# A change to a kernel

A Trainium2 kernel in raw Bass. Each change is traced through the code before it is run; then its result is given, and at the end why.

## The inputs

From the reference program:

~~~python
kernel_name = 'mk_recurrent_d2_jaxref_r8_15bdc5'
~~~

The reference program's inputs, by name, type and shape:

~~~text
L0_attn_x: float32 [2, 1024, 256]
L0_attn_time_maa_x: float32 [1, 1, 256]
L0_attn_time_maa_w: float32 [1, 1, 256]
L0_attn_time_maa_k: float32 [1, 1, 256]
L0_attn_time_maa_v: float32 [1, 1, 256]
L0_attn_time_maa_r: float32 [1, 1, 256]
L0_attn_time_maa_g: float32 [1, 1, 256]
L0_attn_time_maa_w1: float32 [256, 160]
L0_attn_time_maa_w2: float32 [5, 32, 256]
L0_attn_time_decay: float32 [1, 1, 256]
L0_attn_time_decay_w1: float32 [256, 64]
L0_attn_time_decay_w2: float32 [64, 256]
L0_attn_time_faaaa: float32 [4, 64]
L0_attn_W_r: float32 [256, 256]
L0_attn_W_k: float32 [256, 256]
L0_attn_W_v: float32 [256, 256]
L0_attn_W_g: float32 [256, 256]
L0_attn_W_o: float32 [256, 256]
L0_attn_ln_gamma: float32 [256]
L0_attn_ln_beta: float32 [256]
L0_ffn_w_gate: float32 [256, 1024]
L0_ffn_w_up: float32 [256, 1024]
L0_ffn_w_down: float32 [1024, 256]
L1_attn_w_in: float32 [1024, 256]
L1_attn_w_param: float32 [1032, 256]
L1_attn_w_out: float32 [256, 512]
L1_ffn_w_gate: float32 [1024, 256]
L1_ffn_w_up: float32 [1024, 256]
L1_ffn_w_down: float32 [256, 1024]
~~~

## The kernel

This version passes the check below. Parts that the changes do not touch are left out, as marked.

~~~python
from contextlib import ExitStack
import concourse.bass as bass
from concourse import mybir
F32 = mybir.dt.float32
BF16 = mybir.dt.bfloat16
I8 = mybir.dt.int8
ALU = mybir.AluOpType
ACT = mybir.ActivationFunctionType
AX = mybir.AxisListType
P = 128
TOKENS, BATCH, C = 2048, 2, 256
T = 256
NT = TOKENS // T
NQ = T // P
CH = C // P
HEADS, HD = 4, 64
DMIX, NMIX, DDEC = 32, 5, 64
HID = 1024
# ... lines 19 to 28 left out
VEC = {n: i for i, n in enumerate(["maa_x", "maa_w", "maa_k", "maa_v", "maa_r", "maa_g", "decay", "bonus", "gamma", "beta"])}
FEAT = {"w": 0, "k": 1, "v": 2, "r": 3, "g": 4}
FILLS = [["xT", "mix_w", "dw", "k", "L0", "k0T", "p3g", "F0"],
         ["p0g", "mix_k", "p1g", "mix_g", "L1", "kv", "p3u", "yT"],
         ["p0u", "mix_r", "p1u", "r", "g", "p2g", "Y0", "s0"],
         ["a", "mix_v", "w", "v", "p2u", "Y1"],
         ["xT1", "csum", "C1", "bt0", "sc1", "ys1", "n1u", "n3u"],
         ["dt", "B0", "res0", "bt1", "sc3", "n0g", "n2g", "s1"],
         ["X0", "B1", "res1", "sc0", "st", "n0u", "n2u", "F1"],
         ["X1", "C0", "csT", "sc2", "ys0", "n1g", "n3g"]]
BANKS = len(FILLS)
RING = BANKS // 2
BANK = {n: b for b, names in enumerate(FILLS) for n in names}
NTH = {n: i + 1 for names in FILLS for i, n in enumerate(names)}
PER = [len(names) for names in FILLS]
LAST_FILLS = ["xT1", "dt", "X0", "X1", "csum", "B0", "B1", "C0", "C1", "n0g", "n0u", "n1g", "n1u", "res0", "res1",
# ... lines 45 to 54 stand in the diff
class Tile:
    def __init__(self, reg, off=0, first=False, last=False):
        self.reg, self.off, self.first, self.last = reg, off, first, last
    def count(self, per, n):
        return n + per * self.off if self.reg is None else self.reg * per + (n + per * self.off)
    def place(self, name):
        if self.last:
            i = LAST_FILLS.index(name)
            return i % BANKS, FILLED_BEFORE[i % BANKS] + i // BANKS + 1
        if self.first:
            return FIRST[name]
        b = BANK[name]
        return b, self.count(PER[b], NTH[name] + EXTRA[b])
    def at(self):
        return self.off if self.reg is None else self.reg + self.off
    def next(self):
        return Tile(self.reg, self.off + 1)
def build_block(nc, A):
    with ExitStack() as ctx:
        def sb(name, shape, dt=F32):
            return ctx.enter_context(nc.sbuf_tensor(name, shape, dt))
        def sem(name):
            return ctx.enter_context(nc.semaphore(name))
        W = {n: sb("sb_" + n, list(A[n].shape)) for n in A
             if n not in ("x", "out", "cs_dram", "x_dram", "w_mix2b", "w_dec2")}
        low = sb("sb_mix2b_dec2", [P, C])
        W["w_mix2b"], W["w_dec2"] = low[0:DMIX, :], low[DDEC:P, :]
        vec = W["vecs"]
# ... lines 83 to 85 left out
        before = sb("before", [P, P])
        head_reset = sb("head_reset", [P, NQ * SH])
        keep = sb("keep", [P, NT + 1])
        half_neg = sb("half_neg", [P, 8])
# ... lines 90 to 112 left out
        head_var = sb("head_var", [P, NQ * HEADS])
# ... lines 114 to 130 left out
        cs_col = sb("cs_col", [P, NQ * SCH])
        to_end = sb("to_end", [P, NQ * SCH])
        chunk_dec = sb("chunk_dec", [P, SCH])
        sp = [sb(f"sp{i}", [P, NQ * SH]) for i in range(4)]
        S1 = sb("S1", [P, SCH, SD])
        gate = sb("gate", [P, SH // 2, T])
        thB = [sb(f"thB{i}", [P, 512]) for i in range(2)]
        thFB = sb("thFB", [P, NQ * C])
        hidB = sb("hidB", [P, 8, T])
        Xnat = gate[:, :, :].rearrange("p a b -> p (a b)").rearrange("p (q n) -> p q n", q=NQ)
        Brow, Xrow = (hidB[:, 4 * i:4 * i + 4, :].rearrange("p a b -> p (a b)").rearrange(
            "p (q c d) -> p q c d", q=NQ, c=SCH) for i in range(2))
        xn1 = habs[:, 0:2, :]
        psum = ctx.enter_context(nc.psum_tensor("psum", [P, BANKS, 512], F32))
        def ps(t, name):
            return psum[:, t.place(name)[0], :]
# ... lines 147 to 153 stand in the diff
        pool_step = sem("pool_step")
        act_step = sem("act_step")
        dve_step = sem("dve_step")
        passed = sem("passed")
        carry_ready = sem("carry_ready")
        xn_ready = sem("xn_ready")
        xn1_ready = sem("xn1_ready")
        xxx_ready = sem("xxx_ready")
        a_ready = sem("a_ready")
        mix_ready = sem("mix_ready")
        g_tanh = sem("g_tanh")
        lev_ready = sem("lev_ready")
        lev_done = sem("lev_done")
        lev_taken = sem("lev_taken")
        sums_ready = sem("sums_ready")
# ... lines 169 to 220 left out
        def wait_freed(eng, t, name):
            b, n = t.place(name)
            eng.wait_ge(freed[b], n + 1)
        def free(ins, t, name):
            ins.then_inc(freed[t.place(name)[0]], 1)
        def flat(t):
            return t[:, :, :].rearrange("p a b -> p (a b)")
        def block_decay(s):
            return dec[:, BLOCKS[s]:BLOCKS[s] + CH * T // s]
        cs_dram, x_dram = A["cs_dram"], A["x_dram"]
        def rounds(eng, one):
            one(Tile(None, 0, first=True), None)
            with eng.Fori(1, NT) as it:
                one(Tile(it), Tile(it, -1))
            one(None, Tile(None, NT - 1, last=True))
        @block.sync
        def _(sp_):
            def load(names, group):
# ... lines 239 to 244 stand in the diff
                sp_.wait_ge(s, value)
                sp_.sem_inc(passed, 1)
            def one(a, b, last=False):
                if a:
                    wait(xn_ready, a.count(1, 1))
                    sp_.dma_start(X[:, :, :], tokens("x", a.at() * T if last else a.next().at() * T)).then_inc(x_loaded, 16)
                    wait(x1_saved, a.count(1, 1))
                    if b:
                        wait(xn1_ready, b.count(1, 1))
                    sp_.dma_start(x1[:, :, :], tokens("x", a.at() * T)).then_inc(x1_loaded, 16)
                if b:
                    wait_freed(sp_, b, "X1")
                    sp_.sem_inc(passed, 1)
                    wait(X_rows, b.count(16, 16))
                    sp_.dma_start(x_dram.rearrange("(q p n) -> p q n", q=NQ, p=P), Xnat).then_inc(X_stored, 16)
                    wait_freed(sp_, b, "csum")
                    sp_.sem_inc(passed, 1)
                    wait(cs_loaded, b.count(64, 16))
                    sp_.dma_start(cs_dram.rearrange("(q p h) -> p q h", q=NQ, p=P), cs_nat[:, :, :]).then_inc(cs_stored, 16)
                    wait(cs_stored, b.count(16, 32))
                    sp_.dma_start(cs16[:, :], cs_dram.rearrange("(c p) -> c p", p=P)).then_inc(cs_loaded, 16)
                    sp_.dma_start(flat(cs_row), cs_dram.partition_broadcast(P)).then_inc(cs_loaded, 16)
                    n = SEQ_T * SH
                    for q in range(NQ):
                        sp_.dma_start(cs_half[64 * q:64 * q + 64, :],
                                      cs_dram[q * n:(q + 1) * n].partition_broadcast(64)).then_inc(cs_loaded, 16)
                    wait(X_stored, b.count(16, 32))
                    sp_.dma_start(Xrow.rearrange("p q c d -> p (q c) d"),
                                  x_dram.rearrange("(c p d) -> p c d", p=P, d=SD)).then_inc(X_rows, 16)
                    wait(out_ready, b.count(1, 2))
                    sp_.dma_start(tokens("out", b.at() * T), thFB[:, :].rearrange("p (q c) -> p q c", q=NQ)).then_inc(
                        out_stored, 16)
            for s in (X_rows, X_stored, cs_stored, cs_loaded, out_stored):
                sp_.sem_inc(s, 16)
            for s in (x1_saved, out_ready):
# ... lines 280 to 292 stand in the diff
            one(None, Tile(None, NT - 1, last=True))
            sp_.wait_ge(out_stored, 16 * (NT + 1))
        @block.gpsimd
        def _(pool):
            steps = Steps(pool, pool_step)
            def did(ins):
                steps.did(ins)
                steps.after()
            g = nc.gpsimd
            did(g.memset(ident[:, :], 0.0))
            did(g.affine_select(out=ident[:, :], in_=ident[:, :], compare_op=ALU.not_equal, fill=1.0, base=0,
                                pattern=[[-1, P]], channel_multiplier=1))
            did(g.memset(half_neg[:, :], -0.5))
            g.memset(rstd[:, :], 1.0).then_inc(const_ready, 1)
            def rsqrt(count, out=rstd, var=var_eps, n=NQ):
                pool.wait_ge(var_ready, count)
                g.tensor_tensor(out[:, :], var[:, :], half_neg[:, 0:n], ALU.pow).then_inc(rstd_ready, 1)
            pool.wait_ge(const_ready, 2)
# ... lines 311 to 336 left out
            def one(a, b):
                if b:
                    pool.wait_ge(cs_loaded, b.count(64, 80))
                    pool.sem_inc(passed, 1)
                    g.affine_select(out=cs_row[:, :, :], in_=cs_row[:, :, :], compare_op=ALU.is_ge, fill=NEG, base=0,
                                    pattern=[[0, NQ * SCH], [1, P]], channel_multiplier=-1).then_inc(cs_masked, 1)
                if a:
                    rsqrt(a.count(3, 2))
                if b:
                    pool.wait_ge(cs_half_exp, b.count(1, 1))
                    wait_freed(pool, b, "C1")
                    g.tensor_tensor(cs_half[:, :], cs_half[:, :], BC[:, 1, :, :].rearrange("p t h -> p (t h)"),
                                    ALU.mult).then_inc(Cdec_ready, 1)
                if a:
                    rsqrt(a.count(3, 3), head_rstd, head_var, NQ * HEADS)
                    rsqrt(a.count(3, 4))
                steps.restart()
            rounds(pool, one)
        @block.scalar
        def _(act):
            steps = Steps(act, act_step)
            a_ = nc.scalar
            def ffn_tanh(t, name, buf, ready, made=None):
# ... lines 360 to 362 left out
                a_.activation(buf[:, :], ps(t, name + "g")[:, :], ACT.Tanh, scale=0.5).then_inc(ready, 1)
            def ffn_abs(t, n):
                wait_freed(act, t, f"p{n}u")
                if n >= 2:
                    act.wait_ge(beats_ready, t.count(1, 1))
                i = 2 * (n % 2)
                a_.activation(habs[:, i:i + 2, :], hid[:, 2 * n:2 * n + 2, :], ACT.Abs).then_inc(abs_ready, 1)
            def copy(t, dst, name, parts):
                wait_filled(act, t, name)
                free(a_.activation(dst, ps(t, name)[:, :].rearrange("p (h t) -> p h t", h=parts), ACT.Identity), t, name)
            def bc(t, name, which, pair):
                wait_filled(act, t, name)
                src = ps(t, name)[:, :].rearrange("p (m s t) -> p m s t", m=2, s=NQ)
                for par in range(2):
                    for s in range(NQ):
                        cols = BC[64 * s:64 * s + 64, which, :, :].rearrange("p t (m e) -> p e m t", e=2)
                        ins = a_.activation(cols[:, par, 2 * pair:2 * pair + 2, :],
                                            src[64 * par:64 * par + 64, :, s, :], ACT.Identity)
                free(ins, t, name)
            def x_copy(t, q):
                act.wait_ge(X_stored, t.count(16, 16))
                wait_filled(act, t, f"X{q}")
                free(a_.activation(Xnat[:, q, :], ps(t, f"X{q}")[:, :], ACT.Identity), t, f"X{q}")
            def xnT_copy(t):
                wait_filled(act, t, "xT")
                free(a_.activation(xnT[:, :, 1:T + 1], ps(t, "xT")[:, :].rearrange("p (h t) -> p h t", h=CH),
                                   ACT.Identity), t, "xT")
            def one(a, b):
                def res_tanhs(n):
                    wait_filled(act, b, f"res{n}")
                    a_.activation(gate[:, 2 * n:2 * n + 2, :].rearrange("p a b -> p (a b)"), ps(b, f"res{n}")[:, :],
                                  ACT.Tanh, scale=0.5).then_inc(res_tanh, 1)
                def L_exps(s):
                    act.wait_ge(cs_masked, b.count(1, 1))
                    for n in range(s * SCH, (s + 1) * SCH):
                        ins = a_.activation(cs_row[:, n, :], cs_row[:, n, :], ACT.Exp, bias=cs_col[:, n:n + 1])
                    ins.then_inc(L_exp, 1)
                def rank_tanh():
                    wait_filled(act, a, "a")
                    a_.activation(aT[:, :], ps(a, "a")[:, 0:T], ACT.Tanh).then_inc(a_ready, 1)
                    free(a_.activation(aT4, ps(a, "a")[0:DMIX, T:2 * T], ACT.Tanh), a, "a")
                def x1_kept():
                    act.wait_ge(x1_ready, b.count(1, 1))
                    act.wait_ge(out_ready, b.count(1, 1))
                    a_.activation(flat(x1_prev), flat(x1), ACT.Identity).then_inc(x1_saved, 1)
                def softplus():
                    wait_filled(act, b, "dt")
                    steps.did(a_.activation(sp[0][:, :], ps(b, "dt")[:, 0:NQ * SH], ACT.Abs))
                    steps.after()
                    steps.did(a_.activation(sp[1][:, :], sp[0][:, :], ACT.Exp, scale=-1.0))
                    steps.after()
                    a_.activation(sp[2][:, :], sp[1][:, :], ACT.Ln, bias=1.0).then_inc(soft_ready, 1)
                def decay_tanh():
                    wait_filled(act, a, "dw")
                    free(a_.activation(decT, ps(a, "dw")[DDEC:P, 0:T], ACT.Tanh), a, "dw")
                def decay_exp():
                    wait_filled(act, a, "w")
                    for h in range(CH):
                        ins = a_.activation(dec[:, h * T:(h + 1) * T], ps(a, "w")[:, h * T:(h + 1) * T], ACT.Exp,
                                            bias=vec[:, 2 * VEC["decay"] + h:2 * VEC["decay"] + h + 1])
                    free(ins, a, "w")
                def block_decays():
                    act.wait_ge(sums_ready, a.count(1, 1))
                    a_.activation(dec[:, :], dec[:, :], ACT.Exp, scale=-1.0).then_inc(dec_ready, 1)
                def receptances():
                    wait_filled(act, a, "r")
                    a_.activation(flat(rT), ps(a, "r")[:, :], ACT.Identity)
                    for h in range(CH):
                        u0 = 2 * VEC["bonus"] + h
                        ins = a_.activation(rU[:, h, :], ps(a, "r")[:, h * T:(h + 1) * T], ACT.Identity,
                                            scale=vec[:, u0:u0 + 1])
                    free(ins, a, "r")
                def gate_tanh():
                    wait_filled(act, a, "g")
                    a_.activation(flat(gT), ps(a, "g")[:, :], ACT.Tanh, scale=0.5).then_inc(g_tanh, 1)
                def sums_exp():
                    act.wait_ge(cs_loaded, b.count(64, 80))
                    steps.did(a_.activation(chunk_dec[:, :], cs_half[:, :].rearrange("p (c w) -> p c w", w=P)[:, :, P - 1],
                                            ACT.Exp))
                    steps.after()
                    a_.activation(cs_half[:, :], cs_half[:, :], ACT.Exp).then_inc(cs_half_exp, 1)
                def others():
                    wait_filled(act, a, "L0")
                    wait_filled(act, a, "L1")
                    for e in range(2):
                        free(a_.activation(other[:, e, :, :].rearrange("p g x -> p (g x)"), lev_pair[0:64, e, 0:CH * NQ * 64],
                                           ACT.Identity), a, f"L{e}")
                def end_exp():
                    act.wait_ge(end_arg, b.count(1, 1))
                    a_.activation(to_end[:, :], to_end[:, :], ACT.Exp).then_inc(to_end_ready, 1)
                def squares():
                    act.wait_ge(yc_ready, a.count(1, 1))
                    a_.activation(flat(ysq), flat(yc), ACT.Square).then_inc(ysq_ready, 1)
                def ffn_tanh_0():
                    wait_filled(act, a, "F0")
                    a_.activation(thF[:, :], ps(a, "F0")[:, :], ACT.Tanh, scale=0.25).then_inc(thF_ready, 1)
                def out_scaled():
                    wait_filled(act, a, "yT")
                    for h in range(CH):
                        g0, b0 = 2 * VEC["gamma"] + h, 2 * VEC["beta"] + h
                        ins = a_.activation(ynT[:, h, :], ps(a, "yT")[:, h * T:(h + 1) * T], ACT.Identity,
                                            scale=vec[:, g0:g0 + 1], bias=vec[:, b0:b0 + 1])
                    free(ins, a, "yT")
# ... lines 466 to 468 left out
                def ffn_tanh_1():
                    act.wait_ge(out_stored, b.count(16, 16))
                    wait_filled(act, b, "F1")
                    a_.activation(thFB[:, :], ps(b, "F1")[:, :], ACT.Tanh, scale=0.25).then_inc(thFB_ready, 1)
                if a and b:
# ... lines 474 to 479 left out
                    ffn_abs(a, 0)
# ... lines 481 to 485 left out
                    ffn_abs(a, 1)
                    block_decays()
                    receptances()
# ... lines 489 to 493 left out
                    gate_tanh()
# ... lines 495 to 505 left out
                    copy(a, y[:, :, :], "Y0", NQ)
                    ffn_abs(a, 2)
                    ffn_abs(a, 3)
                    ffn_tanh(b, "n0", thB[0], thB_ready)
                    squares()
                    ffn_tanh(b, "n1", thB[1], thB_ready)
                    ffn_tanh_0()
                    out_scaled()
                    ffn_tanh(b, "n2", thB[0], thB_ready, "n0")
                    ffn_tanh(b, "n3", thB[1], thB_ready, "n1")
                    next_copied()
                    ffn_tanh_1()
                elif a:
                    rank_tanh()
                    ffn_tanh(a, "p0", th[0], th_ready)
                    decay_tanh()
                    ffn_tanh(a, "p1", th[1], th_ready)
                    ffn_abs(a, 0)
                    decay_exp()
                    copy(a, kT[:, :, :], "k", CH)
                    block_decays()
# ... lines 527 to 539 stand in the diff
                    out_scaled()
                    next_copied()
                else:
                    copy(b, xn1T[:, :, :], "xT1", CH)
                    x1_kept()
                    softplus()
                    x_copy(b, 0)
                    x_copy(b, 1)
                    bc(b, "B0", 0, 0)
                    bc(b, "B1", 0, 1)
                    bc(b, "C0", 1, 0)
                    bc(b, "C1", 1, 1)
                    ffn_tanh(b, "n0", thB[0], thB_ready)
                    ffn_tanh(b, "n1", thB[1], thB_ready)
                    act.wait_ge(X_stored, b.count(16, 32))
                    res_tanhs(0)
                    res_tanhs(1)
                    sums_exp()
                    end_exp()
                    L_exps(0)
                    L_exps(1)
                    ffn_tanh(b, "n2", thB[0], thB_ready, "n0")
# ... lines 562 to 569 stand in the diff
        def _(dve):
            steps = Steps(dve, dve_step)
            did, after = steps.did, steps.after
            d = nc.vector
            for t in (flat(xnT), own[:, :, :, :].rearrange("p a b c -> p (a b c)"), S[:, :, :, :].rearrange("p a b c -> p (a b c)")):
                did(d.memset(t, 0.0))
            for t in (head_reset[:, :], keep[:, :]):
                did(d.memset(t, 1.0))
            after()
            for t in (head_reset[:, :].rearrange("p (a b) -> p a b", b=SH)[:, :, 0:1],
                      keep[:, 0:NT].rearrange("p (a b) -> p a b", b=NT // BATCH)[:, :, 0:1]):
                did(d.memset(t, 0.0))
            after()
            dve.sem_inc(const_ready, 1)
            def norm_stats(src):
                for q in range(NQ):
# ... lines 586 to 600 left out
            dve.wait_ge(const_ready, 2)
# ... lines 602 to 604 left out
            dve.wait_ge(loads["vecs"], 16)
# ... lines 606 to 616 left out
            def hidden_p(t, n):
                hidden(t, f"p{n}", n, th[n % 2], th_ready, hid)
            def hidden_n(t, n):
                hidden(t, f"n{n}", n, thB[n % 2], thB_ready, hid if t.last else hidB)
            def mix_scaled(t, f):
                wait_filled(dve, t, "mix_" + f)
                for h in range(CH):
                    ins = d.scalar_tensor_tensor(out=mixed[f][:, h, :], in0=ps(t, "mix_" + f)[:, h * T:(h + 1) * T],
                                                 scalar=vcol("maa_" + f, h), in1=dxT[:, h, :],
                                                 op0=ALU.add, op1=ALU.mult)
                    if h == 0:
                        did(ins)
                free(ins, t, "mix_" + f)
            def mix_add(t, f):
                wait_freed(dve, t, "mix_" + f)
                d.tensor_tensor(mixed[f][:, :, :], mixed[f][:, :, :], xnT[:, :, 1:T + 1],
                                ALU.add).then_inc(mix_ready, 1)
# ... lines 634 to 658 left out
            def level_step(t, n):
                dve.wait_ge(lev_done, t.count(6, n + 1))
                if n == 0:
                    dve.sem_inc(passed, 1)
                    taken = did(d.copy_predicated(own[:, :, :, :].rearrange("p e g x -> p e (g x)"),
                                                  same[:, :].rearrange("p (e x) -> p e x", e=2), lev_pair[:, :, 0:256]))
                for ins in level_update(t, LEVELS[n]):
                    did(ins)
                if n == 0:
                    after(taken)
                level_take(n, 256 if n == 0 else 0).then_inc(lev_ready, 1)
            def last_update(t):
                wait_filled(dve, t, "L0")
                wait_filled(dve, t, "L1")
# ... lines 673 to 675 left out
            def sparse_compare(t, m, i):
                if i == 0:
                    dve.wait_ge(abs_ready, t.count(4, 2 * m + 2))
                first, count = (0, 3, 5)[i], 3 - i
                did(d.tensor_tensor(beats[:, first:first + count, :], habs[:, i:i + 1, :].to_broadcast([P, count, T]),
# ... lines 681 to 686 left out
            def sparse_sums():
                did(d.tensor_tensor(wins[:, 0:2, :], b3[:, :, 0, :], b3[:, :, 1, :], ALU.add))
                did(d.tensor_tensor(wins[:, 2:4, :], beats[:, 1:3, :], beats[:, 3:5, :], ALU.add))
# ... lines 690 to 694 left out
            def sparse_count():
                sparse_sums()
# ... lines 697 to 706 left out
            def differences(t):
                wait_freed(dve, t, "xT")
# ... lines 709 to 716 left out
            def one(a, b):
# ... lines 718 to 724 left out
                def next_stats():
                    dve.wait_ge(x_loaded, a.count(16, 32))
                    norm_stats(X)
# ... lines 728 to 731 left out
                def gate_0():
                    dve.wait_ge(g_tanh, a.count(1, 1))
                    free(d.scalar_tensor_tensor(out=flat(gT), in0=flat(gT), scalar=1.0, in1=ps(a, "g")[:, :],
                                                op0=ALU.add, op1=ALU.mult), a, "g")
                def states_0():
                    wait_filled(dve, a, "kv")
                    kv = ps(a, "kv")[:, :].rearrange("p (q h c) -> p q h c", q=NQ, h=CH)
                    for q in range(NQ):
                        if q:
                            after()
                        for h in range(CH):
                            whole = BLOCKS[128] + h * NQ + q
                            for par in range(2):
                                r, cols = slice(64 * par, 64 * par + 64), slice(64 * par, 64 * par + 64)
                                ins = d.scalar_tensor_tensor(out=S[r, q + 1, h, cols], in0=S[r, q, h, cols],
                                                             scalar=dec[r, whole:whole + 1], in1=kv[r, q, h, cols],
# ... lines 748 to 750 left out
                    free(ins, a, "kv")
                y3, yc3, ysq3 = (flat(t).rearrange("p (n d) -> p n d", d=HD) for t in (y, yc, ysq))
                def centred():
                    wait_freed(dve, a, "Y0")
                    wait_filled(dve, a, "Y1")
                    free(d.tensor_tensor(flat(y), flat(y), ps(a, "Y1"), ALU.add), a, "Y1")
                    wait_freed(dve, a, "Y1")
# ... lines 758 to 763 left out
                def variances():
# ... lines 765 to 767 left out
                    d.tensor_scalar(head_var[:, :], gsum[:, :], 1.0 / HD, GN_EPS, ALU.mult, ALU.add).then_inc(var_ready, 1)
# ... lines 769 to 776 left out
                def out_gated():
                    wait_freed(dve, a, "yT")
                    d.tensor_tensor(flat(ygT), flat(ynT), flat(gT), ALU.mult).then_inc(yg_ready, 1)
                def residual_0():
                    wait_filled(dve, a, "s0")
                    wait_freed(dve, a, "F0")
                    free(d.tensor_tensor(thF[:, :], thF[:, :], ps(a, "s0")[:, :], ALU.mult), a, "s0")
                    wait_freed(dve, a, "s0")
# ... lines 785 to 858 left out
                if a and b:
                    state_kept()
                    hidden_p(a, 0)
                    mix_scaled(a, "w")
                    mix_add(a, "w")
                    mix_scaled(a, "k")
                    prefixes()
                    mix_scaled(a, "r")
                    mix_add(a, "k")
                    mix_scaled(a, "v")
                    mix_add(a, "r")
                    hidden_p(a, 1)
                    sums()
                    mix_add(a, "v")
                    decay_sums(a)
                    mix_scaled(a, "g")
                    mix_add(a, "g")
                    dve.wait_ge(dec_ready, a.count(1, 1))
                    level_step(a, 0)
                    next_stats()
                    level_step(a, 1)
                    sparse_compare(a, 0, 0)
                    level_step(a, 2)
                    sparse_compare(a, 0, 1)
                    sparse_compare(a, 0, 2)
                    level_step(a, 3)
                    sparse_sums()
                    level_step(a, 4)
                    sparse_rest()
                    level_step(a, 5)
                    gate_0()
# ... lines 890 to 894 left out
                    hidden_p(a, 2)
# ... lines 896 to 898 left out
                    hidden_p(a, 3)
# ... lines 900 to 903 left out
                    gated_1()
                    sparse_select(1)
                    centred()
                    hidden_n(b, 0)
                    variances()
                    hidden_n(b, 1)
                    out_normed()
                    next_normed()
                    ffn_gate_0()
                    out_gated()
                    hidden_n(b, 2)
                    residual_0()
                    hidden_n(b, 3)
                    normed_1()
                    differences(a.next())
# ... lines 919 to 937 stand in the diff
                    sparse_compare(a, 0, 0)
                    level_step(a, 1)
# ... lines 940 to 961 stand in the diff
                    ffn_gate_0()
                    out_gated()
                    residual_0()
                    differences(a.next())
                    normed_1()
                else:
                    prefixes()
                    sums()
                    hidden_n(b, 0)
                    hidden_n(b, 1)
                    res_gate(0)
                    res_gate(1)
                    end_args()
                    B_decayed()
                    decayed_scores(0)
# ... lines 977 to 983 left out
            differences(Tile(None, 0, first=True))
            rounds(dve, one)
        @block.tensor
        def _(pe):
# ... lines 988 to 1004 left out
            def packed(n, width):
                return lambda h, c, w: W[n][:, h * width + c:h * width + c + w]
            def halves_of(t):
                return lambda h: t[:, h, :]
            def hidden_pair(t, name, w, pair, x):
                weights_first(t, name, packed(w, HID), CH, [2 * pair * P, (2 * pair + 1) * P], x)
            def project_p(t, n, suffix):
                hidden_pair(t, f"p{n}{suffix}", {"g": "f_gate", "u": "f_up"}[suffix], n, lambda h: xnT[:, h, 1:T + 1])
            def ffn_p(t, n):
                project_p(t, n, "g")
                project_p(t, n, "u")
# ... lines 1016 to 1018 left out
            def ffn_down(t, name, w, units):
                project(t, name, [(q * C, P, [units[:, m, q * P:(q + 1) * P] for m in range(8)],
                                   [W[w][:, m * C:(m + 1) * C] for m in range(8)]) for q in range(NQ)])
# ... lines 1022 to 1031 left out
            def mix_four(t):
                for f in "wkrv":
                    open_bank(t, "mix_" + f)
                for h in range(CH):
                    for f in "wkrv":
                        r = slice(32 * FEAT[f], 32 * FEAT[f] + 32)
                        ins = t_.matmul(ps(t, "mix_" + f)[:, h * T:(h + 1) * T], W["w_mix2a"][r, h * P:(h + 1) * P],
# ... lines 1039 to 1041 left out
            def mix_g(t):
                project(t, "mix_g", [(h * T, P, [W["w_mix2b"][:, h * P:(h + 1) * P]], [aT4]) for h in range(CH)])
            def proj(t, f):
                i = "rkvgo".index(f)
                weights_first(t, f, lambda h, c, w: W["w_rkvgo"][:, i * 2 * C + h * C + c:i * 2 * C + h * C + c + w],
# ... lines 1047 to 1058 left out
            def level_first(t):
                open_bank(t, "L0")
                open_bank(t, "L1")
# ... lines 1062 to 1079 left out
            def y_products(t):
                open_bank(t, "Y0")
                open_bank(t, "Y1")
                for q in range(NQ):
                    for h in range(CH):
                        n = q * C + h * P
                        t_.matmul(ps(t, "Y1")[:, n:n + P], rT[:, h, q * P:(q + 1) * P], S[:, q, h, :],
                                  start=(n == 0), stop=False, skip_group_check=True)
                lo, hi = slice(0, 64), slice(64, P)
                for q in range(NQ):
                    for hd in range(HEADS):
                        e, g, c = hd % 2, (hd // 2) * NQ + q, slice(hd * HD, hd * HD + HD)
                        out = slice(q * C + hd * HD, q * C + hd * HD + HD)
                        t_.matmul(ps(t, "Y0")[lo, out], own[lo, e, g, :], v[lo, q, c], start=True, stop=True,
                                  skip_group_check=True)
                        last_1 = t_.matmul(ps(t, "Y1")[hi, out], own[hi, e, g, :], v[hi, q, c], start=False, stop=True,
                                           skip_group_check=True)
                        last_0 = t_.matmul(ps(t, "Y0")[hi, out], other[:, e, g, :], v[lo, q, c], start=True, stop=True,
                                           skip_group_check=True)
                close_bank(last_0, t, "Y0")
                close_bank(last_1, t, "Y1")
            def tokens_first(w, width, q, col):
                return (col, P, [xn1T[:, h, q * P:(q + 1) * P] for h in range(CH)],
                        [W[w][:, h * width:(h + 1) * width] for h in range(CH)])
# ... lines 1104 to 1136 left out
                            r = half_rows(s)
                            cd = cs_half[r, c * P:(c + 1) * P].rearrange("p (n e) -> p e n", e=2)
                            ins[s] = t_.matmul(y_out(t, s, c, par), S1[r, c, :], cd[:, par, :], start=False, stop=True,
                                               skip_group_check=True)
                for s in range(NQ):
                    close_bank(ins[s], t, f"ys{s}")
            def loaded(first, group, count):
                if first:
                    pe.wait_ge(loads[group], 16 * count)
            def one(a, b):
                first_a, first_b = not b, a and b and (a.reg is not None)
                def rank_mix():
                    pe.wait_ge(xxx_ready, a.count(1, 1))
                    loaded(first_a, "mix", 3)
                    w1 = packed("w_mix1", NMIX * DMIX)
                    project(a, "a", [(0, P, [w1(h, 0, P) for h in range(CH)], [xxxT[:, h, :] for h in range(CH)]),
# ... lines 1153 to 1159 stand in the diff
                    mix_four(a)
                def decay_in():
                    loaded(first_a, "proj", 3)
                    pe.wait_ge(mix_ready, a.count(5, 1))
                    project(a, "dw", [(0, DDEC, [W["w_dec1"][:, h * DDEC:(h + 1) * DDEC] for h in range(CH)],
                                       [mixed["w"][:, h, :] for h in range(CH)])], first_row=DDEC)
                def decay_out():
                    wait_freed(pe, a, "dw")
                    project(a, "w", [(h * T, P, [W["w_dec2"][:, h * P:(h + 1) * P]], [decT]) for h in range(CH)])
# ... lines 1169 to 1177 stand in the diff
                    pe.wait_ge(mix_ready, a.count(5, 4))
                    project(a, "v", [(q * C, P, [mixed["v"][:, h, q * P:(q + 1) * P] for h in range(CH)],
                                      [W["w_rkvgo"][:, 4 * C + h * C:4 * C + (h + 1) * C] for h in range(CH)])
                                     for q in range(NQ)])
                def gate_in():
                    pe.wait_ge(mix_ready, a.count(5, 5))
                    proj(a, "g")
                def first_levels():
                    wait_freed(pe, a, "k")
                    wait_freed(pe, a, "r")
                    level_first(a)
                def keys_turned():
                    pe.wait_ge(k0_ready, a.count(1, 1))
                    open_bank(a, "k0T")
                    for q in range(NQ):
                        for h in range(CH):
# ... lines 1194 to 1196 left out
                def chunk_states():
# ... lines 1198 to 1200 left out
                    project(a, "kv", [(q * C + h * P, P, [k0n[:, q, h * P:(h + 1) * P]], [v[:, q, h * P:(h + 1) * P]])
                                      for q in range(NQ) for h in range(CH)])
                def outputs():
                    wait_freed(pe, a, "kv")
                    wait_freed(pe, a, "L0")
                    wait_freed(pe, a, "L1")
                    pe.wait_ge(q0_ready, a.count(1, 1))
                    y_products(a)
                def down_0():
                    loaded(first_a, "down0", 1)
                    pe.wait_ge(sparse_ready, a.count(2, 2))
                    ffn_down(a, "F0", "f_down", hid)
                def out_turned():
                    pe.wait_ge(yn_ready, a.count(1, 1))
                    transposes(a, "yT", y)
                def out_0():
                    pe.wait_ge(yg_ready, a.count(1, 1))
                    project(a, "s0", [(q * C, P, [ygT[:, h, q * P:(q + 1) * P] for h in range(CH)],
                                       [W["w_rkvgo"][:, 8 * C + h * C:8 * C + (h + 1) * C] for h in range(CH)])
                                      for q in range(NQ)])
                def next_turned():
                    pe.wait_ge(xn_ready, a.count(1, 2))
                    transposes(a.next(), "xT", xn)
# ... lines 1224 to 1226 left out
                def steps_and_X0():
                    loaded(first_b, "ssd", 6)
# ... lines 1229 to 1271 left out
                def across():
# ... lines 1273 to 1276 left out
                    loaded(first_b, "ffn1", 3)
                def out_1():
                    wait_freed(pe, b, "ys0")
                    wait_freed(pe, b, "ys1")
                    project(b, "s1", [(q * C, P, [gate[:, m, q * P:(q + 1) * P] for m in range(SH // 2)],
                                       [W["w_sout"][:, m * C:(m + 1) * C] for m in range(SH // 2)])
                                      for q in range(NQ)])
                if a and b:
                    gates_0()
                    turned_1()
                    rank_mix()
                    steps_and_X0()
                    mixes()
                    X1()
                    decay_in()
                    ffn_p(a, 1)
# ... lines 1293 to 1298 stand in the diff
                    ssd_proj(b, "B0", "w_B", 0)
                    ssd_proj(b, "B1", "w_B", 1)
                    level(a, 1)
                    ssd_proj(b, "C0", "w_C", 0)
                    level(a, 2)
                    ssd_proj(b, "C1", "w_C", 1)
                    level(a, 3)
                    gate_in()
                    level(a, 4)
                    ssd_proj(b, "res0", "w_res", 0)
                    level(a, 5)
                    ssd_proj(b, "res1", "w_res", 1)
                    level_last(a)
                    project_p(a, 2, "g")
                    keys_turned()
                    turned_sums()
                    turned_B()
                    project_p(a, 2, "u")
                    chunk_states()
                    project_p(a, 3, "g")
                    scores(0)
                    project_p(a, 3, "u")
                    scores(1)
                    states()
                    outputs()
                    within()
                    across()
                    ffn_n(b, 0)
                    ffn_n(b, 1)
                    down_0()
                    out_turned()
                    ffn_n(b, 2)
                    out_0()
                    ffn_n(b, 3)
                    next_turned()
# ... lines 1334 to 1350 stand in the diff
                    project_p(a, 2, "u")
                    level(a, 3)
                    project_p(a, 3, "g")
# ... lines 1354 to 1359 stand in the diff
                    outputs()
                    down_0()
                    out_turned()
                    out_0()
                    next_turned()
                else:
                    turned_1()
                    steps_and_X0()
                    X1()
                    carries()
                    for name, w in (("B", "w_B"), ("C", "w_C")):
                        for half in range(2):
                            ssd_proj(b, f"{name}{half}", w, half)
                    ffn_n(b, 0)
                    ffn_n(b, 1)
# ... lines 1375 to 1389 left out
            pe.wait_ge(const_ready, 2)
            pe.wait_ge(xn_ready, 1)
            transposes(Tile(None, 0, first=True), "xT", xn)
            rounds(pe, one)
# ... lines 1394 to 1397 left out
def _layout(np, v):
    pre = "L0_attn_"
    vecs = np.stack([v[pre + n].reshape(C) for n in
                     ("time_maa_x", "time_maa_w", "time_maa_k", "time_maa_v", "time_maa_r", "time_maa_g",
                      "time_decay", "time_faaaa", "ln_gamma", "ln_beta")])
    out = {"x": v[pre + "x"].reshape(TOKENS, C),
           "vecs": vecs.reshape(len(VEC), CH, P).transpose(2, 0, 1).reshape(P, len(VEC) * CH),
# ... lines 1405 to 1410 left out
    def units(w):
        return w.reshape(C, 2, P, 4).transpose(0, 1, 3, 2).reshape(C, HID)
    out["f_gate"] = _tiles(np, units(v["L0_ffn_w_gate"]))
    out["f_up"] = _tiles(np, units(v["L0_ffn_w_up"]))
# ... lines 1415 to 1442 left out
~~~

## The check

Each version is built for the chip and then run in the instruction-level simulator with its race detector on. The run must end, and the outputs must be finite and agree with the reference within bounds. A version can fail by a data race, a semaphore race, a deadlock, NaN or inf, wrong values, a read of memory that it has not written, or a refusal by the build. The simulator fills memory that was never written with NaN and refuses most reads of bytes that still belong to an earlier tile.

## Change 1, to the kernel above

~~~diff
--- before.py
+++ after.py
@@ -45,10 +45,10 @@
               "csT", "bt0", "bt1", "sc0", "sc2", "sc1", "sc3", "n2g", "n2u", "st", "n3g", "n3u", "ys0", "ys1", "F1",
               "s1"]
 FIRST_FILLS = [["xT", "mix_w", "dw", "k", "L0", "k0T", "F0"],
-               ["mix_k", "mix_g", "L1", "kv", "yT"],
+               ["mix_k", "L1", "kv", "yT"],
                ["mix_r", "r", "g", "Y0", "s0"],
-               ["a", "mix_v", "w", "v", "Y1"],
-               ["p0g", "p2g"], ["p0u", "p2u"], ["p1g", "p3g"], ["p1u", "p3u"]]
+               ["a", "mix_v", "v", "Y1"],
+               ["p0g", "p2g"], ["p0u", "w", "p2u"], ["p1g", "mix_g", "p3g"], ["p1u", "p3u"]]
 FIRST = {n: (b, i + 1) for b, names in enumerate(FIRST_FILLS) for i, n in enumerate(names)}
 EXTRA = [len(names) - (PER[b] if b < RING else 0) for b, names in enumerate(FIRST_FILLS)]
 FILLED_BEFORE = [EXTRA[b] + (NT * PER[b] + (b == BANK["xT"]) if b < RING else (NT - 1) * PER[b]) for b in range(BANKS)]
@@ -147,7 +147,7 @@
         lev_pair = psum[:, BANK["L0"]:BANK["L0"] + 2, :]
         filled = [sem(f"filled{b}") for b in range(BANKS)]
         freed = [sem(f"freed{b}") for b in range(BANKS)]
-        loads = {g: sem("loads_" + g) for g in ("vecs", "ffn0", "mix", "proj", "down0", "ssd", "ffn1")}
+        loads = {g: sem("loads_" + g) for g in ("vecs", "ffn0", "ffn0_rest", "mix", "proj", "down0", "ssd", "ffn1")}
         x_loaded = sem("x_loaded")
         const_ready = sem("const_ready")
         masks_ready = sem("masks_ready")
@@ -239,6 +239,10 @@
                 for n in names:
                     dst = W[n] if n in ("w_mix2b", "w_dec2") else W[n][:, :]
                     sp_.dma_start(dst, A[n]).then_inc(loads[group], 16)
+            def ffn_units(first, end, group):
+                for n in ("f_gate", "f_up"):
+                    sp_.dma_start(W[n].rearrange("p (h c) -> p h c", h=CH)[:, :, first:end],
+                                  A[n].rearrange("p (h c) -> p h c", h=CH)[:, :, first:end]).then_inc(loads[group], 16)
             def tokens(name, first):
                 return A[name][bass.ds(first, T), :].rearrange("(q p) c -> p q c", p=P)
             def wait(s, value):
@@ -280,13 +284,14 @@
                 sp_.sem_inc(s, 1)
             sp_.dma_start(X[:, :, :], tokens("x", 0)).then_inc(x_loaded, 16)
             load(["vecs"], "vecs")
+            ffn_units(0, 2 * P, "ffn0")
             load(["w_mix1", "w_mix2a", "w_mix2b"], "mix")
-            load(["f_gate", "f_up"], "ffn0")
             load(["w_dec1", "w_dec2", "w_rkvgo"], "proj")
+            ffn_units(2 * P, HID, "ffn0_rest")
             load(["f_down"], "down0")
+            one(Tile(None, 0, first=True), None)
             load(["w_dt", "w_X", "w_B", "w_C", "w_res", "w_sout"], "ssd")
             load(["n_gate", "n_up", "n_down"], "ffn1")
-            one(Tile(None, 0, first=True), None)
             with sp_.Fori(1, NT - 1) as it:
                 one(Tile(it), Tile(it, -1))
             one(Tile(None, NT - 1), Tile(None, NT - 2), last=True)
@@ -527,13 +532,13 @@
                     receptances()
                     copy(a, v[:, :, :], "v", NQ)
                     ffn_abs(a, 1)
-                    gate_tanh()
                     ffn_tanh(a, "p2", th[0], th_ready, "p0")
                     ffn_tanh(a, "p3", th[1], th_ready, "p1")
                     ffn_abs(a, 2)
+                    ffn_abs(a, 3)
                     others()
-                    ffn_abs(a, 3)
                     copy(a, k0n[:, :, :], "k0T", NQ)
+                    gate_tanh()
                     copy(a, y[:, :, :], "Y0", NQ)
                     squares()
                     ffn_tanh_0()
@@ -562,8 +567,9 @@
                     ffn_tanh(b, "n3", thB[1], thB_ready, "n1")
                     ffn_tanh_1()
                 steps.restart()
+            act.wait_ge(const_ready, 2)
+            a_.activation(head_var[:, :], half_neg[:, :], ACT.Identity)
             act.wait_ge(loads["vecs"], 16)
-            act.wait_ge(const_ready, 2)
             xnT_copy(Tile(None, 0, first=True))
             rounds(act, one)
         @block.vector
@@ -919,19 +925,18 @@
                     result()
                 elif a:
                     state_kept()
-                    hidden_p(a, 0)
                     mix_scaled(a, "w")
                     mix_add(a, "w")
                     mix_scaled(a, "k")
                     mix_add(a, "k")
+                    hidden_p(a, 0)
                     mix_scaled(a, "r")
                     mix_add(a, "r")
                     mix_scaled(a, "v")
                     mix_add(a, "v")
                     decay_sums(a)
                     hidden_p(a, 1)
-                    mix_scaled(a, "g")
-                    mix_add(a, "g")
+                    next_stats()
                     dve.wait_ge(masks_ready, 1)
                     dve.wait_ge(dec_ready, a.count(1, 1))
                     level_step(a, 0)
@@ -940,22 +945,23 @@
                     sparse_compare(a, 0, 1)
                     sparse_compare(a, 0, 2)
                     level_step(a, 2)
-                    gate_0()
-                    sparse_sums()
+                    mix_scaled(a, "g")
+                    mix_add(a, "g")
                     level_step(a, 3)
                     hidden_p(a, 2)
                     level_step(a, 4)
+                    sparse_sums()
+                    hidden_p(a, 3)
+                    level_step(a, 5)
                     sparse_rest()
-                    level_step(a, 5)
-                    hidden_p(a, 3)
                     last_update(a)
                     sparse_select(0)
                     compare(1)
                     states_0()
                     sparse_count()
                     sparse_select(1)
-                    next_stats()
                     centred()
+                    gate_0()
                     variances()
                     out_normed()
                     next_normed()
@@ -1153,7 +1159,6 @@
                                      (T, DMIX, [w1(h, P, DMIX) for h in range(CH)], [xxxT[:, h, :] for h in range(CH)])])
                 def gates_0():
                     wait_freed(pe, a, "xT")
-                    loaded(first_a, "ffn0", 2)
                     ffn_p(a, 0)
                 def mixes():
                     pe.wait_ge(a_ready, a.count(1, 1))
@@ -1169,9 +1174,10 @@
                 def keys():
                     pe.wait_ge(mix_ready, a.count(5, 2))
                     proj(a, "k")
-                def receptances():
+                def gate_mix():
                     wait_freed(pe, a, "a")
                     mix_g(a)
+                def receptances():
                     pe.wait_ge(mix_ready, a.count(5, 3))
                     proj(a, "r")
                 def values():
@@ -1293,6 +1299,7 @@
                     carries()
                     decay_out()
                     keys()
+                    gate_mix()
                     receptances()
                     values()
                     first_levels()
@@ -1334,17 +1341,22 @@
                     out_1()
                     ffn_1(b, hidB)
                 elif a:
+                    wait_freed(pe, a, "xT")
+                    pe.wait_ge(loads["ffn0"], 32)
+                    project_p(a, 0, "g")
                     rank_mix()
-                    gates_0()
+                    project_p(a, 0, "u")
                     mixes()
-                    ffn_p(a, 1)
                     decay_in()
+                    pe.wait_ge(loads["ffn0_rest"], 32)
+                    project_p(a, 1, "g")
                     decay_out()
+                    project_p(a, 1, "u")
                     keys()
                     receptances()
                     values()
                     first_levels()
-                    gate_in()
+                    gate_mix()
                     level(a, 1)
                     project_p(a, 2, "g")
                     level(a, 2)
@@ -1354,6 +1366,7 @@
                     level(a, 4)
                     project_p(a, 3, "u")
                     level(a, 5)
+                    gate_in()
                     level_last(a)
                     keys_turned()
                     chunk_states()
~~~

### Trace

1. The hunks in order.
- FIRST_FILLS: `mix_g` moves from bank 1 to bank 6 and `w` from bank 3 to bank 5, for the first tile only.
- `loads` gains `ffn0_rest`.
- `ffn_units` loads column ranges of `f_gate` and `f_up`; the sync preamble is reordered, and `one(first)` comes before the `ssd` and `ffn1` loads.
- ACT, first tile: `gate_tanh` moves behind the `k0T` copy, and `ffn_abs(a, 3)` goes ahead of `others`.
- ACT preamble: a new Identity activation from `half_neg` to `head_var`.
- DVE, first tile: `hidden_p(0)`, `next_stats`, `mix_g` work, `sparse_sums`, `sparse_rest`, `hidden_p(3)` and `gate_0` move.
- PE: the `ffn0` wait leaves `gates_0`; `gate_mix` is split from `receptances`; the first-tile order is new, with `gate_in` after `level(a, 5)`.

2. Fill tables. The new lengths are 7, 4, 5, 4, 2, 3, 3, 2, so EXTRA is -1, -4, -3, -2, 2, 3, 3, 2. For tile 1, `xT` gets 8 + 1 - 1 = 8, the fill after the seven of tile 0. Bank 1 gives 8 + 1 - 4 = 5, after four. Bank 5 for the b side at `it` = 1 gives NTH + 3, after three. Do the first-tile PE issues follow each list? Bank 5: `p0u`, `w`, `p2u`. Bank 6: `p1g`, `mix_g`, `p3g`. Bank 3: `a`, `mix_v`, `v`, `Y1`. Bank 2: `mix_r`, `r`, `g`, `Y0`, `s0`. All match the PE order.

3. Loads. `ffn0` gets two DMAs, 32, and PE waits for 32 before `p0g`. Pair 0 reads columns `2 * pair * P` = 0 to 255 of each half, which is what `ffn_units(0, 2 * P, ...)` writes. The rest, 256 to 1023, is waited on at `ffn0_rest` >= 32 before `p1g`. `W[n].rearrange` is called on the tensor itself, where other printed lines slice first; no printed line shows whether the handle takes it, so a small doubt stays. `one(first)` needs `xn_ready` >= 1 and the preset `x1_saved`, neither of which depends on the later loads.

4. The new activation. Is `half_neg` written? Pool's memset passes `did`, which includes `steps.after()`, before Pool's `const_ready` increment, and ACT waits for 2. Shapes: `half_neg` is [P, 8], `head_var` is [P, NQ * HEADS] = [P, 8]. DVE overwrites `head_var` only in `variances`, after waits on later ACT instructions; the Trainium skill's ScalarE queue is strict FIFO. No fault here.

5. `next_stats` early. It waits for `x_loaded` >= 32, which `one(first)` supplies. `var_ready` is taken by Pool as 2, then 3, then 4; DVE still signals statistics, variances, then those of `residual_0`. The order holds.

6. First-tile start. `w` in bank 5 needs `p0u` freed, by `hidden_p(0)` on DVE, which sits after `mix_add(a, "k")`; `mix_w` and `mix_k` come from `mixes`, already issued. `decay_sums` needs `w`, which ACT handles in `decay_exp`. `mix_g` in bank 6 needs `p1g` freed by `hidden_p(1)`, before any level step. `p3g` needs `mix_g` freed, by `mix_scaled(a, "g")` after `level_step(a, 2)`; PE issues `p3g` after `level(a, 3)`. No loop among these.

7. Levels and hidden units. `hidden_p(3)` now precedes `level_step(a, 5)`; `p3u` is issued before `level(a, 5)`, and the p3 tanh on ACT is ahead of `ffn_abs(a, 2)`. `ffn_abs(a, 3)` ahead of `others` waits only for `p3u` to be freed. The place of the `beats_ready` increment is left out, but DVE waits on the later abs only at `compare(1)`, after `sparse_rest`.

8. `gate_0` and bank 2. The new DVE tail is `sparse_select(1)`, `centred()`, `gate_0()`, `variances()`. Can `centred` finish before `gate_0` has run? `centred` opens with `wait_freed(dve, a, "Y0")`. In FIRST_FILLS bank 2 is `["mix_r", "r", "g", "Y0", "s0"]`, so `Y0` has n = 4 and the wait is `eng.wait_ge(freed[b], n + 1)`, that is `freed[2]` >= 5.

9. Who increments `freed[2]`? The base is 1 by the pattern of the other waits: `mix_add` waits n + 1 = 3 for `mix_w` in bank 0 with only `xT` and `mix_w` freed, hence one initial unit. Then `mix_scaled(a, "r")` makes 2, ACT `receptances` 3, `gate_0` 4 through `free(..., a, "g")`, and ACT `copy(a, y[:, :, :], "Y0", NQ)` 5. `gate_tanh` only does `.then_inc(g_tanh, 1)` and frees nothing. With `gate_0` still behind `centred` on the same DVE queue, the count can be 4 at most, even if PE wrote `Y0` unguarded.

10. Does another path supply the missing unit? `s0` and the next tile's bank-2 fills come only after `centred`: `out_turned` waits for `yn_ready`, and `out_0` for `yg_ready` from `out_gated`, later on DVE. In the before version `gate_0` stood after `level_step(a, 2)`, well ahead of `centred`. In the steady branch `gate_0` still follows `level_step(a, 5)`, so only tile 0 is hit. DVE waits on its own later instruction; ACT, PE and sync then stop behind it.

11. Weighing. The bank 2 wait is met on every schedule in the first tile, and nothing before it shows a race or an unwritten read. The only earlier doubt is the `rearrange` on a handle. The forecast is a hang at `wait_freed(dve, a, "Y0")` in `centred`.

Verdict before the run: it deadlocks (chance of passing: 3 in 100).

### Result

The version deadlocked.

~~~text
DeadlockException: Deadlock detected!
simulate(): machine quiescent with 12 timeline(s) still parked — deadlock:
  Core 0: PE waits for ACT, ACT waits for PE.
  The program has branches, so an instruction said to be still to come may never run.
  Core 0: PE is stuck at I-1662 (EventSemaphore, just before kernel.py:1092): freed2 (Sem110) is 3 and must be >= 4. ACT I-412 (Activation, kernel.py:377) would add 1, but ACT is stuck at it; 14 more instructions would add to it.
  Core 0: ACT is stuck at I-412 (Activation, kernel.py:377): filled2 (Sem102) is 3 and must be >= 4. PE I-1690 (Matmult, kernel.py:1103) would add 1, but comes 28 instructions after I-1662, where PE is stuck; 13 more instructions would add to it.
  Core 0: PL is stuck at I-307 (TensorTensor, kernel.py:314): var_ready (Sem152) is 2 and must be >= 3. DVE I-899 (TensorScalarPtr, kernel.py:774
~~~

## Trying a fix

Steps 8 to 10 found it. In the message PE needs `freed2` >= 4 to open `Y0`, and `gate_0` owes that unit; ACT's wait on `filled2` follows. While `g` comes before `Y0` in bank 2's list, `gate_0` must precede `centred`; directly ahead keeps the late gate. The text is cut at PL.

~~~diff
--- before.py
+++ after.py
@@ -961,6 +961,6 @@
                     sparse_count()
                     sparse_select(1)
+                    gate_0()
                     centred()
-                    gate_0()
                     variances()
                     out_normed()
~~~

`gate_0` waits only for `g_tanh`, and ACT's `gate_tanh` stands ahead of its `Y0` copy, so `g` is freed without `Y0` and PE can open that bank. The later wait on `Y0` also orders the `gT` write before `out_gated`. The remaining risk is a race in the moved DVE work or the new loads that the hang hid, in left-out lines; it looks modest. Chance of passing: 85 in 100.

The patched version passed the check.

The run confirms that the moved line ends the deadlock and that no later fault shows in the simulator; the patched version was not run on a chip. It cures the fault, since `g` is freed before `Y0` is needed. It gives up the place of `gate_0` behind `centred`. Ahead of `sparse_select(1)` would also meet the rule. The other hunks passed together; none was tested alone.

## Why change 1 failed

A bank's next fill waits until the earlier one is freed, so the instruction that frees `g` must not stand behind a wait for `Y0` on its own queue. The first tile's list for bank 2 puts `Y0` directly after `g`. Before the change, `gate_0` ran after `level_step(a, 2)`, ahead of `centred`.

A chip would hang too (not run): the Trainium skill's page on debugging hangs lists an unsatisfiable set of semaphore waits as a cause.

The trace in hindsight. The forecast was right; steps 8 and 9 decided it. One phrase in step 7 is false: `ffn_abs(a, 3)` does not wait only for `p3u`, since for n >= 2 it also waits for `beats_ready`; `ffn_abs(a, 2)` ahead of it waits for the same count, so the forecast does not change. Step 9's bound of 4 allows for an unguarded `Y0`; the message shows 3, because PE itself waits for 4 before filling `Y0`, so the ACT copy never adds its unit. The trace did not use that PE wait, whose `open_bank` body is left out. Step 11's DVE stop is not printed, as the message is cut; PL's `var_ready` of 2 shows that `variances`, behind `centred`, had not signalled, and the patch that moves only `gate_0` bears the stop out. Step 9's base of 1 was inferred from `mix_add` and agrees with the printed 3. Step 3's doubt about `W[n].rearrange` is settled, since the build produced a program. Steps 5 to 7 rest partly on left-out helper bodies, but the patched version keeps the moves they examine and passed.

To carry over. When a change moves the instruction that frees a bank's fill, moves a wait ahead of it, or reorders the bank's fills, check that no earlier instruction on that engine's queue waits, directly or through other engines, for a later fill of the same bank.
